# Rework of the start-up path (first-group loads, a second PSUM bank, key zeroing) and respacing of the attention stages, with the output staging moved to other buffers

A Trainium2 kernel in raw Bass, reviewed for correctness before it was run.

## The reference

~~~python
import numpy as np
import jax
import jax.numpy as jnp
def _softmax(x, axis=-1):
    return jax.nn.softmax(x, axis=axis)
def _gelu(x):
    return jax.nn.gelu(x, approximate=True)
def _silu(x):
    return jax.nn.silu(x)
def _sigmoid(x):
    return jax.nn.sigmoid(x)
def _layernorm(x, axis=-1, eps=1e-05):
    m = jnp.mean(x, axis=axis, keepdims=True)
    v = jnp.var(x, axis=axis, keepdims=True)
    return (x - m) / jnp.sqrt(v + eps)
def _scatter_add(tgt, idx, src, axis=0):
    return tgt.at[idx].add(src)
def _segment_sum(src, seg, n):
    return jax.ops.segment_sum(src, seg, n)
kernel_name = 'mk_cond_resid_d2_seqx_r2_36115d'
def setup_inputs(seed: int=0):
    np.random.seed(seed)
    _w = jnp.asarray
    def _rec_inputs():
        import jax
        import jax.numpy as jnp
        _rk = jax.random.key(seed)
        x = -7.109e-05 + 0.9999 * jax.random.normal(jax.random.fold_in(_rk, 1), (32, 128, 1024), jnp.float32)
        _lenS = 128 - jax.random.randint(jax.random.fold_in(_rk, 7), (32,), 0, max(1, 128 // 4) + 1, jnp.int32)
        _lenS2 = 128 - jax.random.randint(jax.random.fold_in(_rk, 8), (32,), 0, max(1, 128 // 4) + 1, jnp.int32)
        itok_B_1_198 = jax.random.randint(jax.random.fold_in(_rk, 11), (32,), 1, 199, jnp.int32)
        cond_1 = jax.random.uniform(jax.random.fold_in(_rk, 12), (32, 1), jnp.float32, 0.0, 1.37214)
        return (x, itok_B_1_198, cond_1)
    x, itok_B_1_198, cond_1 = _rec_inputs()
    def _L0_cond_setup():
        import jax, jax.numpy as jnp
        import numpy as np
        B, C, T = (128, 128, 1024)
        S, D = (200, 128)
        key = jax.random.key(seed)
        k1, k2, k3 = jax.random.split(key, 3)
        x = jax.random.normal(k1, (B, C, T), dtype=jnp.float32)
        conditions = jax.random.randint(k2, (B,), 0, S, dtype=jnp.int64)
        weights = jax.random.normal(k3, (S, C, D), dtype=jnp.float32) / jnp.sqrt(jnp.float32(C))
        return {'x': x, 'conditions': conditions, 'weights': weights}
    _L0_cond_all = _L0_cond_setup()
    _L0_cond_in = {k: v for k, v in _L0_cond_all.items() if k in ('weights',)}
    del _L0_cond_all
    def _L1_cond_setup():
        import jax, jax.numpy as jnp
        import numpy as np
        B, S, D_MODEL, NHEAD = (4, 1024, 1024, 16)
        HEAD_DIM = D_MODEL // NHEAD
        key = jax.random.key(seed)
        ks = jax.random.split(key, 6)
        scale = 1.0 / np.sqrt(D_MODEL)
        return {'hidden_states': jax.random.normal(ks[0], (B, S, D_MODEL), dtype=jnp.float32), 'attention_precision': jax.random.uniform(ks[1], (B, 1, 1), dtype=jnp.float32, minval=0.5, maxval=2.0), 'Wq': jax.random.normal(ks[2], (D_MODEL, D_MODEL), dtype=jnp.float32) * scale, 'Wk': jax.random.normal(ks[3], (D_MODEL, D_MODEL), dtype=jnp.float32) * scale, 'Wv': jax.random.normal(ks[4], (D_MODEL, D_MODEL), dtype=jnp.float32) * scale, 'Wo': jax.random.normal(ks[5], (D_MODEL, D_MODEL), dtype=jnp.float32) * scale}
    _L1_cond_all = _L1_cond_setup()
    _L1_cond_in = {k: v for k, v in _L1_cond_all.items() if k in ('Wq', 'Wk', 'Wv', 'Wo')}
    del _L1_cond_all
    return {'x': x, 'itok_B_1_198': itok_B_1_198, 'cond_1': cond_1, 'L0_cond_weights': _L0_cond_in['weights'], 'L1_cond_Wq': _L1_cond_in['Wq'], 'L1_cond_Wk': _L1_cond_in['Wk'], 'L1_cond_Wv': _L1_cond_in['Wv'], 'L1_cond_Wo': _L1_cond_in['Wo']}
def reference(x, itok_B_1_198, cond_1, L0_cond_weights, L1_cond_Wq, L1_cond_Wk, L1_cond_Wv, L1_cond_Wo):
    import jax
    import jax.numpy as jnp
    def _L0_cond_ref(x, conditions, weights):
        import jax, jax.numpy as jnp
        import numpy as np
        B, C, T = (128, 128, 1024)
        S, D = (200, 128)
        w = weights[conditions]
        return jnp.einsum('bct,bcd->bdt', x, w)
    def _L1_cond_ref(hidden_states, attention_precision, Wq, Wk, Wv, Wo):
        import jax, jax.numpy as jnp
        import numpy as np
        B, S, D_MODEL, NHEAD = (4, 1024, 1024, 16)
        HEAD_DIM = D_MODEL // NHEAD
        b, s, _ = hidden_states.shape
        def proj(x, W):
            y = jnp.einsum('bsd,ed->bse', x, W)
            return y.reshape(b, s, NHEAD, HEAD_DIM).transpose(0, 2, 1, 3)
        q = proj(hidden_states, Wq)
        k = proj(hidden_states, Wk)
        v = proj(hidden_states, Wv)
        beta = jnp.minimum(attention_precision, 4.0)[:, None]
        q = q * beta
        scores = jnp.einsum('bhqd,bhkd->bhqk', q, k) / np.sqrt(HEAD_DIM)
        causal = jnp.tril(jnp.ones((s, s), dtype=bool))
        scores = jnp.where(causal, scores, jnp.finfo(scores.dtype).min)
        attn = jax.nn.softmax(scores, axis=-1)
        out = jnp.einsum('bhqk,bhkd->bhqd', attn, v)
        out = out.transpose(0, 2, 1, 3).reshape(b, s, D_MODEL)
        return jnp.einsum('bsd,ed->bse', out, Wo)
    x = x + _L0_cond_ref(x, itok_B_1_198, L0_cond_weights)
    x = x + _L1_cond_ref(x, cond_1[:, None, :], L1_cond_Wq, L1_cond_Wk, L1_cond_Wv, L1_cond_Wo)
    return x
_drawn_inputs = setup_inputs
def setup_inputs(seed=0):
    import zlib
    import numpy as np
    out = dict(_drawn_inputs(seed))
    spreads = {}
    factors = {}
    for name, (base, spread) in spreads.items():
        noise = np.random.default_rng([zlib.crc32(name.encode()), seed]).standard_normal(out[name].shape)
        drawn = base * np.exp(spread * noise) if base else spread * noise
        out[name] = jnp.asarray(drawn.astype(out[name].dtype))
    for name, factor in factors.items():
        out[name] = (out[name] * factor).astype(out[name].dtype)
    return out
~~~

## The kernel before

This version passed the check below.

~~~python
from contextlib import ExitStack
import numpy as np
import concourse.bass as bass
from concourse import mybir
B, S, D, H, HD = 32, 128, 1024, 16, 64
GB = 4
NG = B // GB
T = GB * S
DC = D // 128
NC = 4
NW = 200
NEG = -3.0e38
def cond_attention(nc, x, idx, cond, w0, wq, wk, wv, wo, mask_d, ident_d, out):
    f32, f32r, i32 = mybir.dt.float32, mybir.dt.float32r, mybir.dt.int32
    ACT, ALU, AX = mybir.ActivationFunctionType, mybir.AluOpType, mybir.AxisListType.X
    pe, act, dve, pool, sp = nc.tensor, nc.scalar, nc.vector, nc.gpsimd, nc.sync
    x1_d = nc.dram_tensor("x1_scratch", [B, 128, D], f32).ap()
    xt_d = nc.dram_tensor("xt_scratch", [NG, 128, DC * T], f32).ap()
    at_d = nc.dram_tensor("at_scratch", [NG, 128, DC * T], f32).ap()
    ctx = ExitStack()
    with ctx:
        def sb(name, shape, dt=f32):
            return ctx.enter_context(nc.sbuf_tensor("t_" + name, shape, dt))
        def pb(name):
            return ctx.enter_context(nc.psum_tensor("p_" + name, [128, 512], f32))
        def sem(name):
            return ctx.enter_context(nc.semaphore(name))
        WH = [sb(f"WH{n}", [128, DC, 512], f32r) for n in range(3)]
        WL = [sb(f"WL{n}", [128, DC, 512], f32r) for n in range(3)]
        XH = sb("XH", [128, DC, T], f32r)
        XL = sb("XL", [128, DC, T], f32r)
        XS = sb("XS", [128, DC, T])
        VH = sb("VH", [128, GB, 512], f32r)
        VL = sb("VL", [128, GB, 512], f32r)
        QH = sb("QH", [128, T], f32r)
        QL = sb("QL", [128, T], f32r)
        KH = sb("KH", [128, GB, 256], f32r)
        KL = sb("KL", [128, GB, 256], f32r)
        xr = [sb(f"xr{n}", [128, D]) for n in range(2)]
        xh = sb("xh", [128, 512], f32r)
        xl = sb("xl", [128, 512], f32r)
        wr = [sb(f"wr{n}", [128, 128]) for n in range(2)]
        wh = sb("wh", [128, 128], f32r)
        wl = sb("wl", [128, 128], f32r)
        WR = [sb(f"WR{n}", [128, 512]) for n in range(3)]
        SS = [sb(f"SS{n}", [128, 2, 128]) for n in range(2)]
        PP = [sb(f"PP{n}", [128, 2, 128]) for n in range(4)]
        PTH = [sb(f"PTH{n}", [128, 2, 128], f32r) for n in range(2)]
        PTL = [sb(f"PTL{n}", [128, 2, 128], f32r) for n in range(2)]
        AT = [sb(f"AT{n}", [128, T]) for n in range(2)]
        mask = sb("mask", [128, 128])
        ident = sb("ident", [128, 128])
        beta = sb("beta", [128, B])
        ix = sb("ix", [1, B], i32)
        ix2 = sb("ix2", [1, B], i32)
        st = sb("st", [128, GB, 8])
        PJ = [pb("PJ0"), pb("PJ1")]
        SC = [pb("SC0"), pb("SC1")]
        PT = [pb("PT0"), pb("PT1")]
        PV = pb("PV")
        LP = pb("LP")
        class Count:
            def __init__(self, name):
                self.sem, self.n = sem(name), 0
            def done(self, ins, by=1):
                ins.then_inc(self.sem, by)
                self.n += by
                return (self.sem, self.n)
        c_pe, c_act, c_dve = Count("pe_done"), Count("act_done"), Count("dve_done")
        waited = {}
        def wait(eng, *marks):
            for m in marks:
                if m is None:
                    continue
                key = (id(eng), id(m[0]))
                if waited.get(key, 0) < m[1]:
                    waited[key] = m[1]
                    eng.wait_ge(m[0], m[1])
        def PE(ins):
            return c_pe.done(ins)
        def A(ins):
            return c_act.done(ins)
        def V(ins):
            return c_dve.done(ins)
        l_xs = Count("load_xs")
        l_x = [Count(f"load_x{n}") for n in range(2)]
        l_w = [Count(f"load_w{n}") for n in range(2)]
        l_xsb = [Count(f"load_xs_b{b}") for b in range(GB)]
        l_wr = [Count(f"load_wr{n}") for n in range(3)]
        l_c = [Count(f"load_c{n}") for n in range(4)]
        l_x1 = [Count(f"load_x1_{n}") for n in range(2)]
        s_xt = Count("store_xt")
        s_x1 = [Count(f"store_x1_{n}") for n in range(2)]
        s_at = [Count(f"store_at{n}") for n in range(2)]
        s_out = [Count(f"store_out{n}") for n in range(2)]
        def split(dst_h, dst_l, src, src_ready, dst_free, later=1):
            free = list(dst_free)
            wait(act, *src_ready, *free)
            ms = [A(act.activation(dst_h, src, ACT.Copy))]
            def low():
                wait(dve, *src_ready, *free, ms[0])
                ms.append(V(dve.tensor_tensor(dst_l, src, dst_h.bitcast(f32), ALU.subtract)))
            if later:
                at(place[0] + later, low)
            else:
                low()
            return ms
        m_mask = l_c[0].done(sp.dma_start(mask[:], mask_d), 16)
        m_ident = l_c[1].done(sp.dma_start(ident[:], ident_d), 16)
        m_ix = l_c[2].done(sp.dma_start(ix[:], idx), 16)
        m_b = l_c[3].done(sp.dma_start(beta[:], cond.to_broadcast([128, B])), 16)
        wait(dve, m_ix)
        m = V(dve.tensor_scalar(ix2[:], ix[:], 0, NW, ALU.is_lt, ALU.mult))
        wait(dve, m)
        m = V(dve.tensor_tensor(ix[:], ix[:], ix2[:], ALU.add))
        wait(dve, m)
        m_ix = V(dve.tensor_scalar(ix2[:], ix[:], 0, NW - 1, ALU.max, ALU.min))
        wait(dve, m_b)
        m_beta = V(dve.tensor_scalar(beta[:], beta[:], 4.0, None, ALU.min))
        m_kz = V(dve.memset(KH[:].bitcast(f32), 0.0))
        m_kz = V(dve.memset(KL[:].bitcast(f32), 0.0))
        free_wr = [[], [], []]
        w_ready = [[None] * DC for _ in range(3)]
        w_free = [[] for _ in range(3)]
        n_wr = [0]
        def load_weight(slot, src, half, d):
            n = n_wr[0] % 3
            n_wr[0] += 1
            wait(sp, *free_wr[n])
            loaded = l_wr[n].done(sp.dma_start(WR[n][:], src[d * 128:(d + 1) * 128, half * 512:(half + 1) * 512]), 16)
            def finish():
                ms = split(WH[slot][:, d, :], WL[slot][:, d, :], WR[n][:], [loaded], w_free[slot])
                free_wr[n] = ms
                w_ready[slot][d] = ms
            return finish
        todo = []
        place = [0]
        order = [0]
        def at(p, stage):
            order[0] += 1
            todo.append((max(p, place[0]), order[0], stage))
        def hook():
            place[0] += 1
            while True:
                ready = [t for t in todo if t[0] <= place[0]]
                if not ready:
                    return
                t = min(ready)
                todo.remove(t)
                t[2]()
        def weights_at(p, slot, src, half, every=2, lag=3):
            for d in range(DC):
                def start(d=d, p=p):
                    fin = load_weight(slot, src, half, d)
                    at(p + every * d + lag, fin)
                at(p + every * d, start)
        x_free, w0_free = [[], []], [[], []]
        h_free, wh_free, lp_free = [[]], [[]], [[]]
        xs_free = [[] for _ in range(GB)]
        xs_ready = [[] for _ in range(GB)]
        def layer0(g, b, load_p, p, offsets=(3, 4, 6, 8, 11)):
            bb, z = g * GB + b, b % 2
            xb, wb = xr[z], wr[z]
            box = {"x1": [None, None]}
            def load():
                wait(sp, *x_free[z])
                box["x"] = l_x[z].done(sp.dma_start(xb[:], x[bb]), 16)
                wait(sp, m_ix, *w0_free[z])
                r = sp.value_load(ix2[0:1, bb:bb + 1], min_val=0, max_val=NW - 1)
                box["w"] = l_w[z].done(sp.dma_start(wb[:], w0[bass.ds(r, 1), :, :].rearrange("o c d -> (o c) d")), 16)
            def split_w():
                box["ws"] = split(wh[:], wl[:], wb[:], [box["w"]], wh_free[0])
                w0_free[z] = box["ws"]
                split_x(0)
            def split_x(h):
                box["xs"] = split(xh[:], xl[:], xb[:, h * 512:(h + 1) * 512], [box["x"]], h_free[0])
            def half_a(h):
                c = slice(h * 512, (h + 1) * 512)
                wait(pe, *box["ws"], *box["xs"], *lp_free[0])
                pe.matmul(LP[:], wh[:], xh[:], start=True, stop=False)
                pe.matmul(LP[:], wh[:], xl[:], start=False, stop=False)
                mm = PE(pe.matmul(LP[:], wl[:], xh[:], start=False, stop=True))
                h_free[0] = [mm]
                wait(dve, mm)
                box["x1"][h] = V(dve.tensor_tensor(xb[:, c], LP[:], xb[:, c], ALU.add))
                lp_free[0] = [box["x1"][h]]
                if h == 1:
                    wh_free[0] = [mm]
                    wait(sp, *box["x1"])
                    box["st"] = s_x1[z].done(sp.dma_start(x1_d[bb], xb[:]), 16)
            def half_b(h):
                wait(pe, box["x1"][h], m_ident)
                for k in range(4):
                    t = h * 4 + k
                    mm = pe.transpose(LP[:, k * 128:(k + 1) * 128], xb[:, t * 128:(t + 1) * 128], ident[:])
                mm = PE(mm)
                wait(act, mm, *xs_free[b])
                ev = A(act.activation(XS[:, h * 4:h * 4 + 4, b * 128:(b + 1) * 128],
                                      LP[:].rearrange("p (k s) -> p k s", k=4), ACT.Copy))
                lp_free[0] = [ev]
                xs_ready[b].append(ev)
                if h == 1:
                    x_free[z] = [mm, box["st"]]
                    if b == GB - 1:
                        wait(sp, *[m for r in xs_ready for m in r])
                        st_xt.append(s_xt.done(sp.dma_start(xt_d[g], XS[:].rearrange("p d t -> p (d t)")), 16))
            at(load_p, load)
            at(p, split_w)
            at(p + offsets[0], lambda: half_a(0))
            at(p + offsets[1], lambda: split_x(1))
            at(p + offsets[2], lambda: half_b(0))
            at(p + offsets[3], lambda: half_a(1))
            at(p + offsets[4], lambda: half_b(1))
        st_xt = []
        x_ready = [[None] * GB for _ in range(DC)]
        def split_xt(d, free):
            ready = [m for r in xs_ready for m in r]
            ms = split(XH[:, d, :], XL[:, d, :], XS[:, d, :], ready, free)
            for b in range(GB):
                x_ready[d][b] = ms
            return ms
        def split_xt_batch(b, free, later=1):
            cols = slice(b * 128, (b + 1) * 128)
            ms = split(XH[:, :, cols], XL[:, :, cols], XS[:, :, cols], xs_ready[b], free, later)
            for d in range(DC):
                x_ready[d][b] = ms
            return ms
        def reload_xs(src, g, marks, extra=()):
            wait(sp, *marks, *extra)
            m = l_xs.done(sp.dma_start(XS[:].rearrange("p d t -> p (d t)"), src[g]), 16)
            for b in range(GB):
                xs_ready[b][:] = [m]
        nblk = [0]
        pj_free = [[], []]
        def block(lhs, rhs, ready):
            n = nblk[0] % 2
            nblk[0] += 1
            wait(pe, *pj_free[n])
            for d in range(DC):
                wait(pe, *ready(d))
                (lh, ll), (rh, rl) = lhs(d), rhs(d)
                pe.matmul(PJ[n][:], lh, rh, start=(d == 0), stop=False)
                pe.matmul(PJ[n][:], lh, rl, start=False, stop=False)
                mm = pe.matmul(PJ[n][:], ll, rh, start=False, stop=(d == DC - 1))
                if d == DC - 1:
                    mm = PE(mm)
                hook()
            return n, mm
        v_ready, v_free = [None] * GB, [[] for _ in range(GB)]
        q_ready, k_ready = [None], [None]
        q_free, k_free = [[]], [[]]
        def row_block(slot, b):
            cols = slice(b * 128, (b + 1) * 128)
            return block(lambda d: (XH[:, d, cols], XL[:, d, cols]),
                         lambda d: (WH[slot][:, d, :], WL[slot][:, d, :]),
                         lambda d: [*w_ready[slot][d], *x_ready[d][b]])
        def col_block(slot, c):
            cols = slice(c * 128, (c + 1) * 128)
            return block(lambda d: (WH[slot][:, d, cols], WL[slot][:, d, cols]),
                         lambda d: (XH[:, d, :], XL[:, d, :]),
                         lambda d: [*w_ready[slot][d], *[m for b in range(GB) for m in x_ready[d][b]]])
        def v_block(b, later):
            n, mm = row_block(2, b)
            w_free[2] = [mm]
            def empty():
                v_ready[b] = split(VH[:, b, :], VL[:, b, :], PJ[n][:], [mm], v_free[b])
                pj_free[n] = v_ready[b]
            if later:
                at(place[0] + later, empty)
            else:
                empty()
        def q_empty(g, n, mm):
            w_free[0] = [mm]
            wait(dve, mm, m_beta)
            pj = PJ[n][:].rearrange("p (b s) -> p b s", b=GB)
            sc = V(dve.tensor_tensor(pj, pj, beta[:, g * GB:(g + 1) * GB].unsqueeze(2).to_broadcast([128, GB, 128]), ALU.mult))
            q_ready[0] = split(QH[:], QL[:], PJ[n][:], [sc], q_free[0])
            pj_free[n] = q_ready[0]
        def k_empty(n, mm):
            w_free[1] = [mm]
            pj = PJ[n][:].rearrange("p (b s) -> p b s", b=GB)
            free = list(k_free[0])
            wait(act, mm, m_kz, *free)
            parts = [(slice(64 * h, 64 * h + 64), slice(128 * h, 128 * h + 128)) for h in range(2)]
            ms = [A(act.activation(KH[r, :, k], pj[r], ACT.Copy)) for r, k in parts]
            def low():
                wait(dve, mm, *free)
                for h, (r, k) in enumerate(parts):
                    wait(dve, ms[h])
                    ms.append(V(dve.tensor_tensor(KL[r, :, k], pj[r], KH[r, :, k].bitcast(f32), ALU.subtract)))
            at(place[0] + 1, low)
            k_ready[0] = ms
            pj_free[n] = ms
        def last_blocks(g, c):
            banks = [nblk[0] % 2, (nblk[0] + 1) % 2]
            nblk[0] += 2
            cols = slice(c * 128, (c + 1) * 128)
            def step(slot, d):
                n = banks[slot]
                if d == 0:
                    wait(pe, *pj_free[n])
                wait(pe, *w_ready[slot][d], *[m for b in range(GB) for m in x_ready[d][b]])
                lh, ll, rh, rl = WH[slot][:, d, cols], WL[slot][:, d, cols], XH[:, d, :], XL[:, d, :]
                pe.matmul(PJ[n][:], lh, rh, start=(d == 0), stop=False)
                pe.matmul(PJ[n][:], lh, rl, start=False, stop=False)
                mm = pe.matmul(PJ[n][:], ll, rh, start=False, stop=(d == DC - 1))
                if slot == 1:
                    mm = PE(mm)
                    split_xt(d, [mm])
                elif d == DC - 1:
                    mm = PE(mm)
                hook()
                return mm
            for i in range(DC + 2):
                if i < DC:
                    mm = step(0, i)
                    if i == DC - 1:
                        q_empty(g, banks[0], mm)
                if i >= 2:
                    mm = step(1, i - 2)
            k_empty(banks[1], mm)
        sc_free, pt_free = [[], []], [[], []]
        pv_free = [[]]
        ss_free, pp_free, pth_free = [[], []], [[] for _ in range(GB)], [[], []]
        at_free = [[], []]
        n_at = [0]
        at_done = [[] for _ in range(NG)]
        def attention(g, ph, c, p0, places=(0, 2, 4, 5), lags=(2, 4, 5, 8)):
            an = n_at[0] % 2
            n_at[0] += 1
            ev = []
            def unit(u):
                z, o = u % 2, (u % 2) * 256
                box = {}
                bank = SC[z]
                def scores():
                    cols = slice(u * 128, (u + 1) * 128)
                    wait(pe, *q_ready[0], *k_ready[0], *sc_free[z])
                    pe.matmul(bank[:, 0:256], QH[:, cols], KH[:, u, :], start=True, stop=False)
                    pe.matmul(bank[:, 0:256], QH[:, cols], KL[:, u, :], start=False, stop=False)
                    mm = PE(pe.matmul(bank[:, 0:256], QL[:, cols], KH[:, u, :], start=False, stop=True))
                    if u == GB - 1:
                        q_free[0], k_free[0] = [mm], [mm]
                    wait(dve, mm, m_mask, *ss_free[z])
                    ms = V(dve.scalar_tensor_tensor(
                        out=SS[z][:], in0=bank[:, 0:256].rearrange("p (h k) -> p h k", h=2), scalar=HD ** -0.5,
                        in1=mask[:].unsqueeze(1).to_broadcast([128, 2, 128]), op0=ALU.mult, op1=ALU.add))
                    sc_free[z] = [ms]
                    wait(dve, ms)
                    mx = V(dve.tensor_reduce(st[:, u, 0:2], SS[z][:], AX, ALU.max, negate=True))
                    box["mx"] = mx
                def exps():
                    wait(act, box["mx"], *pp_free[u])
                    for h in range(2):
                        me = A(act.activation(PP[u][:, h, :], SS[z][:, h, :], ACT.Exp, bias=st[:, u, h:h + 1],
                                              scale=1.0, accum_out=st[:, u, 2 + h:3 + h]))
                    ss_free[z] = [me]
                    box["e"] = me
                def norm():
                    wait(dve, box["e"])
                    m = V(dve.reciprocal(st[:, u, 4:6], st[:, u, 2:4]))
                    wait(dve, m)
                    box["n"] = V(dve.tensor_tensor(PP[u][:], PP[u][:],
                                                   st[:, u, 4:6].unsqueeze(2).to_broadcast([128, 2, 128]), ALU.mult))
                def turn():
                    wait(pe, box["n"], m_ident, *pt_free[z])
                    pe.transpose(PT[z][:, 0:128], PP[u][:, 0, :], ident[:])
                    mm = PE(pe.transpose(PT[z][:, 128:256], PP[u][:, 1, :], ident[:]))
                    pp_free[u] = [mm]
                    pt = PT[z][:, 0:256].rearrange("p (h k) -> p h k", h=2)
                    box["p"] = split(PTH[z][:], PTL[z][:], pt, [mm], pth_free[z])
                    pt_free[z] = box["p"]
                def values():
                    cc = slice(c * 128, (c + 1) * 128)
                    wait(pe, *box["p"], *v_ready[u], *pv_free[0])
                    out_ = PV[:, o:o + 256]
                    pe.matmul(out_, VH[:, u, cc], PTH[z][:].rearrange("p h k -> p (h k)"), start=True, stop=False)
                    pe.matmul(out_, VH[:, u, cc], PTL[z][:].rearrange("p h k -> p (h k)"), start=False, stop=False)
                    mm = PE(pe.matmul(out_, VL[:, u, cc], PTH[z][:].rearrange("p h k -> p (h k)"), start=False, stop=True))
                    pth_free[z] = [mm]
                    v_free[u] = [mm]
                    if u % 2:
                        pv = PV[:].rearrange("p (u h k) -> p u h k", u=2, h=2)
                        dst = AT[an][:].rearrange("p (b s) -> p b s", b=GB)[:, u - 1:u + 1, :]
                        wait(act, mm, *at_free[an])
                        e0 = A(act.activation(dst[0:64], pv[0:64, :, 0, :], ACT.Copy))
                        wait(dve, mm, *at_free[an])
                        e1 = V(dve.tensor_copy(dst[64:128], pv[64:128, :, 1, :]))
                        ev.extend([e0, e1])
                        pv_free[0] = [e0, e1]
                    if u == GB - 1:
                        wait(sp, *ev)
                        j = ph * NC + c
                        m = s_at[an].done(sp.dma_start(at_d[g][:, j * T:(j + 1) * T], AT[an][:]), 16)
                        at_free[an] = [m]
                        at_done[g].append(m)
                p = p0 + places[u]
                at(p, scores)
                at(p + lags[0], exps)
                at(p + lags[1], norm)
                at(p + lags[2], turn)
                at(p + lags[3], values)
            for u in range(GB):
                unit(u)
        FIRST = 8
        layer0(0, 0, 0, 1, offsets=(2, 3, 4, 6, 7))
        weights_at(1, 2, wv, 0, every=1, lag=1)
        for b in range(1, GB):
            layer0(0, b, 1 if b == 1 else 8 * b, FIRST + 8 * b - 8, offsets=(2, 3, 4, 6, 8))
        weights_at(FIRST + 4, 0, wq, 0)
        weights_at(FIRST + 21, 1, wk, 0)
        while place[0] < FIRST:
            hook()
        for ph in range(2):
            for g in range(NG):
                first, last = ph == 0 and g == 0, g == NG - 1
                base = place[0]
                xs_read = [m for d in range(DC) for m in (x_ready[d][0] or ())]
                if ph == 0 and not last:
                    if not first:
                        for b in range(GB):
                            xs_free[b] = xs_read + st_xt[-1:]
                            xs_ready[b][:] = []
                            layer0(g + 1, b, base + 2 + 18 * b, base + 8 + 18 * b)
                elif ph == 0:
                    reload_xs(xt_d, 0, xs_read, st_xt)
                elif not last:
                    reload_xs(xt_d, g + 1, xs_read)
                else:
                    reload_xs(at_d, 0, xs_read, at_done[0])
                for b in range(GB):
                    if first:
                        xs_free[b] = split_xt_batch(b, [], later=0)
                    v_block(b, 4 if b == 0 and not first else 0)
                if first:
                    for b in range(GB):
                        xs_free[b] = [*xs_free[b], *st_xt]
                        xs_ready[b][:] = []
                        layer0(1, b, place[0] + 1 + 12 * b, place[0] + 3 + 12 * b, offsets=(3, 4, 6, 8, 10))
                if last:
                    weights_at(place[0] + 2, 2, *((wv, 1) if ph == 0 else (wo, 0)))
                for c in range(NC - 1):
                    n, mm = col_block(0, c)
                    q_empty(g, n, mm)
                    n, mm = col_block(1, c)
                    k_empty(n, mm)
                    attention(g, ph, c, place[0] + 3)
                last_blocks(g, NC - 1)
                attention(g, ph, NC - 1, place[0] + 3)
                if last:
                    weights_at(place[0] + 2, 0, *((wq, 1) if ph == 0 else (wo, 1)))
                if last and ph == 0:
                    weights_at(place[0] + 18, 1, wk, 1)
        x1_free = [x_free[0], x_free[1]]
        o_free = [[], []]
        n_out = 0
        xs_read = [m for d in range(DC) for m in x_ready[d][0]]
        stored_x1 = [(c.sem, c.n) for c in s_x1]
        def xs_batch(g, b, marks):
            wait(sp, *marks, *at_done[g])
            cols = slice(b * 128, (b + 1) * 128)
            src = at_d[g].rearrange("p (d t) -> p d t", d=DC)[:, :, cols]
            xs_ready[b][:] = [l_xsb[b].done(sp.dma_start(XS[:, :, cols], src), 16)]
        for b in range(GB):
            xs_batch(1, b, xs_read)
        for g in range(NG):
            turns = [(b, h) for b in range(GB) for h in range(2)]
            if g == 0:
                turns.sort(key=lambda t: t[1])
            for b, half in turns:
                bb, slot = g * GB + b, (2, 0)[half]
                i = n_out % 2
                n_out += 1
                cols = slice(half * 512, (half + 1) * 512)
                wait(sp, *x1_free[i], *stored_x1)
                loaded = l_x1[i].done(sp.dma_start(xr[i][:, 0:512], x1_d[bb][:, cols]), 16)
                n, mm = row_block(slot, b)
                wait(dve, mm, loaded, *(o_free[i] or at_free[i]))
                ev = V(dve.tensor_tensor(AT[i][:], PJ[n][:], xr[i][:, 0:512], ALU.add))
                pj_free[n], x1_free[i] = [ev], [ev]
                wait(sp, ev)
                o_free[i] = [s_out[i].done(sp.dma_start(out[bb][:, cols], AT[i][:]), 16)]
                if half == 1 and g + 1 < NG:
                    ms = split_xt_batch(b, [mm])
                    if g + 2 < NG:
                        at(place[0] + 2, lambda g=g, b=b, ms=ms: xs_batch(g + 2, b, ms))
        for c in [*s_out, *s_at, *s_x1, s_xt]:
            wait(sp, (c.sem, c.n))
_OUT = ((B, S, D), "float32")
def kernel(x, itok_B_1_198, cond_1, L0_cond_weights, L1_cond_Wq, L1_cond_Wk, L1_cond_Wv, L1_cond_Wo):
    import concourse.bacc as bacc
    from concourse.bass_utils import run_bass_kernel_spmd
    f = np.float32
    rows = np.arange(128)
    arrays = {
        "x": np.ascontiguousarray(x),
        "idx": np.ascontiguousarray(itok_B_1_198).reshape(1, B),
        "cond": np.ascontiguousarray(cond_1).reshape(1, B),
        "w0": np.ascontiguousarray(L0_cond_weights),
        "wq": np.ascontiguousarray(np.asarray(L1_cond_Wq).T),
        "wk": np.ascontiguousarray(np.asarray(L1_cond_Wk).T),
        "wv": np.ascontiguousarray(np.asarray(L1_cond_Wv).T),
        "wo": np.ascontiguousarray(np.asarray(L1_cond_Wo).T),
        "mask": np.where(rows[None, :] <= rows[:, None], f(0), f(NEG)).astype(f),
        "ident": np.eye(128, dtype=f),
    }
    nc = bacc.Bacc("TRN2", target_bir_lowering=False, num_devices=1)
    args = [nc.dram_tensor(n, a.shape, mybir.dt.from_np(a.dtype), kind="ExternalInput").ap() for n, a in arrays.items()]
    out = nc.dram_tensor("out", _OUT[0], mybir.dt.from_np(np.dtype(_OUT[1])), kind="ExternalOutput").ap()
    cond_attention(nc, *args, out)
    r = run_bass_kernel_spmd(nc, [arrays], core_ids=[0])
    return r.results[0]["out"]
~~~

## The change

The change shortens the start and evens out engine load in the steady state. The first group's `x` is loaded straight into its slice of `XS`, its two halves alternate between banks `LP` and `PV`, and the key zeroing moves from VectorE to GpSimd. Attention units are spaced more widely, the query evacuation is deferred four steps to match, and one PSUM copy moves from VectorE to ScalarE. Final sums are staged in the idle upper halves of `xr`, so they no longer wait for the `AT` buffers.

~~~diff
--- before.py
+++ after.py
@@ -116,10 +116,11 @@
         wait(dve, m)
         m_ix = V(dve.tensor_scalar(ix2[:], ix[:], 0, NW - 1, ALU.max, ALU.min))
         wait(dve, m_b)
         m_beta = V(dve.tensor_scalar(beta[:], beta[:], 4.0, None, ALU.min))
-        m_kz = V(dve.memset(KH[:].bitcast(f32), 0.0))
-        m_kz = V(dve.memset(KL[:].bitcast(f32), 0.0))
+        c_kz = Count("keys_zeroed")
+        m_kz = c_kz.done(pool.memset(KH[:].bitcast(f32), 0.0))
+        m_kz = c_kz.done(pool.memset(KL[:].bitcast(f32), 0.0))
         free_wr = [[], [], []]
         w_ready = [[None] * DC for _ in range(3)]
         w_free = [[] for _ in range(3)]
         n_wr = [0]
@@ -153,65 +154,83 @@
                 def start(d=d, p=p):
                     fin = load_weight(slot, src, half, d)
                     at(p + every * d + lag, fin)
                 at(p + every * d, start)
+        pv_free = [[]]
         x_free, w0_free = [[], []], [[], []]
         h_free, wh_free, lp_free = [[]], [[]], [[]]
         xs_free = [[] for _ in range(GB)]
         xs_ready = [[] for _ in range(GB)]
-        def layer0(g, b, load_p, p, offsets=(3, 4, 6, 8, 11)):
+        def layer0(g, b, load_p, p, offsets=(3, 4, 6, 8, 11), start=False):
             bb, z = g * GB + b, b % 2
             xb, wb = xr[z], wr[z]
+            tok = slice(b * 128, (b + 1) * 128)
             box = {"x1": [None, None]}
+            banks = (LP, PV) if start else (LP, LP)
+            free_of = (lp_free, pv_free) if start else (lp_free, lp_free)
+            def x_half(h):
+                if start:
+                    return XS[:, h * 4:h * 4 + 4, tok]
+                return xb[:, h * 512:(h + 1) * 512].rearrange("p (k s) -> p k s", k=4)
+            def four(tile):
+                return tile.rearrange("p (k s) -> p k s", k=4)
             def load():
-                wait(sp, *x_free[z])
-                box["x"] = l_x[z].done(sp.dma_start(xb[:], x[bb]), 16)
+                if start:
+                    box["x"] = l_x0[b].done(sp.dma_start(XS[:, :, tok], x[bb].rearrange("p (d s) -> p d s", d=DC)), 16)
+                else:
+                    wait(sp, *x_free[z])
+                    box["x"] = l_x[z].done(sp.dma_start(xb[:], x[bb]), 16)
+                    load_w()
+            def load_w():
                 wait(sp, m_ix, *w0_free[z])
                 r = sp.value_load(ix2[0:1, bb:bb + 1], min_val=0, max_val=NW - 1)
                 box["w"] = l_w[z].done(sp.dma_start(wb[:], w0[bass.ds(r, 1), :, :].rearrange("o c d -> (o c) d")), 16)
             def split_w():
                 box["ws"] = split(wh[:], wl[:], wb[:], [box["w"]], wh_free[0])
                 w0_free[z] = box["ws"]
                 split_x(0)
             def split_x(h):
-                box["xs"] = split(xh[:], xl[:], xb[:, h * 512:(h + 1) * 512], [box["x"]], h_free[0])
+                box["xs"] = split(four(xh[:]), four(xl[:]), x_half(h), [box["x"]], h_free[0])
             def half_a(h):
-                c = slice(h * 512, (h + 1) * 512)
-                wait(pe, *box["ws"], *box["xs"], *lp_free[0])
-                pe.matmul(LP[:], wh[:], xh[:], start=True, stop=False)
-                pe.matmul(LP[:], wh[:], xl[:], start=False, stop=False)
-                mm = PE(pe.matmul(LP[:], wl[:], xh[:], start=False, stop=True))
+                bank = banks[h]
+                wait(pe, *box["ws"], *box["xs"], *free_of[h][0])
+                pe.matmul(bank[:], wh[:], xh[:], start=True, stop=False)
+                pe.matmul(bank[:], wh[:], xl[:], start=False, stop=False)
+                mm = PE(pe.matmul(bank[:], wl[:], xh[:], start=False, stop=True))
                 h_free[0] = [mm]
-                wait(dve, mm)
-                box["x1"][h] = V(dve.tensor_tensor(xb[:, c], LP[:], xb[:, c], ALU.add))
-                lp_free[0] = [box["x1"][h]]
+                wait(dve, mm, *(x_free[z] if start else ()))
+                box["x1"][h] = V(dve.tensor_tensor(four(xb[:, h * 512:(h + 1) * 512]), four(bank[:]), x_half(h), ALU.add))
+                free_of[h][0] = [box["x1"][h]]
                 if h == 1:
                     wh_free[0] = [mm]
                     wait(sp, *box["x1"])
                     box["st"] = s_x1[z].done(sp.dma_start(x1_d[bb], xb[:]), 16)
             def half_b(h):
+                bank = banks[h]
                 wait(pe, box["x1"][h], m_ident)
                 for k in range(4):
                     t = h * 4 + k
-                    mm = pe.transpose(LP[:, k * 128:(k + 1) * 128], xb[:, t * 128:(t + 1) * 128], ident[:])
+                    mm = pe.transpose(bank[:, k * 128:(k + 1) * 128], xb[:, t * 128:(t + 1) * 128], ident[:])
                 mm = PE(mm)
                 wait(act, mm, *xs_free[b])
-                ev = A(act.activation(XS[:, h * 4:h * 4 + 4, b * 128:(b + 1) * 128],
-                                      LP[:].rearrange("p (k s) -> p k s", k=4), ACT.Copy))
-                lp_free[0] = [ev]
+                ev = A(act.activation(XS[:, h * 4:h * 4 + 4, tok], four(bank[:]), ACT.Copy))
+                free_of[h][0] = [ev]
                 xs_ready[b].append(ev)
                 if h == 1:
                     x_free[z] = [mm, box["st"]]
                     if b == GB - 1:
                         wait(sp, *[m for r in xs_ready for m in r])
                         st_xt.append(s_xt.done(sp.dma_start(xt_d[g], XS[:].rearrange("p d t -> p (d t)")), 16))
+            if start:
+                at(load_p if b < 2 else 4 * b + 4, load_w)
             at(load_p, load)
             at(p, split_w)
             at(p + offsets[0], lambda: half_a(0))
             at(p + offsets[1], lambda: split_x(1))
             at(p + offsets[2], lambda: half_b(0))
             at(p + offsets[3], lambda: half_a(1))
             at(p + offsets[4], lambda: half_b(1))
+        l_x0 = [Count(f"load_x0_{b}") for b in range(GB)]
         st_xt = []
         x_ready = [[None] * GB for _ in range(DC)]
         def split_xt(d, free):
             ready = [m for r in xs_ready for m in r]
@@ -268,10 +287,12 @@
             if later:
                 at(place[0] + later, empty)
             else:
                 empty()
-        def q_empty(g, n, mm):
+        def q_empty(g, n, mm, later=0):
             w_free[0] = [mm]
+            at(place[0] + later, lambda: q_empty_now(g, n, mm)) if later else q_empty_now(g, n, mm)
+        def q_empty_now(g, n, mm):
             wait(dve, mm, m_beta)
             pj = PJ[n][:].rearrange("p (b s) -> p b s", b=GB)
             sc = V(dve.tensor_tensor(pj, pj, beta[:, g * GB:(g + 1) * GB].unsqueeze(2).to_broadcast([128, GB, 128]), ALU.mult))
             q_ready[0] = split(QH[:], QL[:], PJ[n][:], [sc], q_free[0])
@@ -283,9 +304,9 @@
             wait(act, mm, m_kz, *free)
             parts = [(slice(64 * h, 64 * h + 64), slice(128 * h, 128 * h + 128)) for h in range(2)]
             ms = [A(act.activation(KH[r, :, k], pj[r], ACT.Copy)) for r, k in parts]
             def low():
-                wait(dve, mm, *free)
+                wait(dve, mm, m_kz, *free)
                 for h, (r, k) in enumerate(parts):
                     wait(dve, ms[h])
                     ms.append(V(dve.tensor_tensor(KL[r, :, k], pj[r], KH[r, :, k].bitcast(f32), ALU.subtract)))
             at(place[0] + 1, low)
@@ -319,14 +340,13 @@
                 if i >= 2:
                     mm = step(1, i - 2)
             k_empty(banks[1], mm)
         sc_free, pt_free = [[], []], [[], []]
-        pv_free = [[]]
         ss_free, pp_free, pth_free = [[], []], [[] for _ in range(GB)], [[], []]
         at_free = [[], []]
         n_at = [0]
         at_done = [[] for _ in range(NG)]
-        def attention(g, ph, c, p0, places=(0, 2, 4, 5), lags=(2, 4, 5, 8)):
+        def attention(g, ph, c, p0, places=(0, 3, 6, 8), lags=(2, 4, 5, 8)):
             an = n_at[0] % 2
             n_at[0] += 1
             ev = []
             def unit(u):
@@ -383,10 +403,9 @@
                         pv = PV[:].rearrange("p (u h k) -> p u h k", u=2, h=2)
                         dst = AT[an][:].rearrange("p (b s) -> p b s", b=GB)[:, u - 1:u + 1, :]
                         wait(act, mm, *at_free[an])
                         e0 = A(act.activation(dst[0:64], pv[0:64, :, 0, :], ACT.Copy))
-                        wait(dve, mm, *at_free[an])
-                        e1 = V(dve.tensor_copy(dst[64:128], pv[64:128, :, 1, :]))
+                        e1 = A(act.activation(dst[64:128], pv[64:128, :, 1, :], ACT.Copy))
                         ev.extend([e0, e1])
                         pv_free[0] = [e0, e1]
                     if u == GB - 1:
                         wait(sp, *ev)
@@ -402,12 +421,12 @@
                 at(p + lags[3], values)
             for u in range(GB):
                 unit(u)
         FIRST = 8
-        layer0(0, 0, 0, 1, offsets=(2, 3, 4, 6, 7))
+        layer0(0, 0, 0, 1, offsets=(2, 2, 4, 4, 5), start=True)
         weights_at(1, 2, wv, 0, every=1, lag=1)
         for b in range(1, GB):
-            layer0(0, b, 1 if b == 1 else 8 * b, FIRST + 8 * b - 8, offsets=(2, 3, 4, 6, 8))
+            layer0(0, b, b if b == 1 else 2 + 2 * b, FIRST + 8 * b - 8, offsets=(2, 3, 4, 6, 8), start=True)
         weights_at(FIRST + 4, 0, wq, 0)
         weights_at(FIRST + 21, 1, wk, 0)
         while place[0] < FIRST:
             hook()
@@ -440,9 +459,9 @@
                 if last:
                     weights_at(place[0] + 2, 2, *((wv, 1) if ph == 0 else (wo, 0)))
                 for c in range(NC - 1):
                     n, mm = col_block(0, c)
-                    q_empty(g, n, mm)
+                    q_empty(g, n, mm, 4)
                     n, mm = col_block(1, c)
                     k_empty(n, mm)
                     attention(g, ph, c, place[0] + 3)
                 last_blocks(g, NC - 1)
@@ -451,9 +470,9 @@
                     weights_at(place[0] + 2, 0, *((wq, 1) if ph == 0 else (wo, 1)))
                 if last and ph == 0:
                     weights_at(place[0] + 18, 1, wk, 1)
         x1_free = [x_free[0], x_free[1]]
-        o_free = [[], []]
+        o_free = [x_free[0], x_free[1]]
         n_out = 0
         xs_read = [m for d in range(DC) for m in x_ready[d][0]]
         stored_x1 = [(c.sem, c.n) for c in s_x1]
         def xs_batch(g, b, marks):
@@ -474,13 +493,13 @@
                 cols = slice(half * 512, (half + 1) * 512)
                 wait(sp, *x1_free[i], *stored_x1)
                 loaded = l_x1[i].done(sp.dma_start(xr[i][:, 0:512], x1_d[bb][:, cols]), 16)
                 n, mm = row_block(slot, b)
-                wait(dve, mm, loaded, *(o_free[i] or at_free[i]))
-                ev = V(dve.tensor_tensor(AT[i][:], PJ[n][:], xr[i][:, 0:512], ALU.add))
+                wait(dve, mm, loaded, *o_free[i])
+                ev = V(dve.tensor_tensor(xr[i][:, 512:1024], PJ[n][:], xr[i][:, 0:512], ALU.add))
                 pj_free[n], x1_free[i] = [ev], [ev]
                 wait(sp, ev)
-                o_free[i] = [s_out[i].done(sp.dma_start(out[bb][:, cols], AT[i][:]), 16)]
+                o_free[i] = [s_out[i].done(sp.dma_start(out[bb][:, cols], xr[i][:, 512:1024]), 16)]
                 if half == 1 and g + 1 < NG:
                     ms = split_xt_batch(b, [mm])
                     if g + 2 < NG:
                         at(place[0] + 2, lambda g=g, b=b, ms=ms: xs_batch(g + 2, b, ms))
~~~

## The check

The check is the build for the chip, then a run in the instruction-level simulator with its race detector on. The run must end, and the outputs must be finite and agree with the reference within bounds. The ways it can end:

A. it passes
B. a data race: two accesses to the same memory (SBUF, PSUM or DRAM) that nothing orders, a PSUM bank conflict among them
C. a semaphore race: a wait that different increments can meet, or an increment or clear that is not ordered with a wait and can change what the wait sees
D. deadlock or hang: instructions wait on each other for ever, whether the build finds the cycle, the simulator stops, or the run times out
E. NaN or inf turns up in an output or on the way
F. wrong values: finite, but they differ from the reference by more than the check allows
G. a read of memory that was never written or still holds another tile's data, or an access out of bounds
H. the build refuses the kernel: no space, an operand or instruction that the hardware rules do not allow, or a check of the builder such as low-precision accumulation
I. the chip stops the program with an error

## The review, before the run

Every `wait` names a mark that has already been emitted, and each engine runs in order. Emission order is therefore a valid execution order, so a wait cycle cannot form. The real risk is a free list read before its last reader was emitted, so the stage places matter.

**Queries (least trusted place).** Let P be the place after a key block. Scores are now emitted at P+3, P+6, P+9 and P+11, and unit 3 sets `q_free` and `k_free`. The next query block ends at P+8. An immediate evacuation there would overwrite `QH` before units 2 and 3 read it.
- `q_empty(g, n, mm, 4)` moves the evacuation to P+12, one step after the last score.
- `last_blocks` still calls `q_empty` with no delay. Its interleaved steps have made 13 hooks by `i == DC - 1`, so this lands at P+13.
- Keys are overwritten from P+16.
- `pj_free[n]` is now set four hooks late, with the low part at five. Bank n is next used eight hooks after the query block, so the list is complete.

**Values.** Each `values` stage runs at score + 8, so the four land at +11, +14, +17 and +19. In the next group `v_block(0)` empties at +12 and the others at +16, +24 and +32. Every `v_free[b]` already holds the last reader. The margin for b=0 is one step.

**Rotating buffers.**
- `PTH`/`PTL`: turns are at 8, 11, 14, 16. Unit 2 follows values 0 (11) and unit 3 follows values 1 (14).
- `SS`: unit 2 at 9 follows exps 0 at 5. Unit 3 at 11 follows exps 1 at 8.
- `PV`: values 2 at 17 follows the evacuation at 14. Both copies are now on ScalarE after `wait(act, mm, *at_free[an])`, and the store waits on `ev`.

**First group in `XS`.** Each batch slice gets one DMA on its own `l_x0[b]`, with no earlier user.
- Raw half h is read by the ScalarE split, the VectorE low part and the VectorE add.
- The transposed result overwrites it after `wait(act, mm, *xs_free[b])`. That transpose waited on `box["x1"][h]`, and the add followed a matmul that waited on both split marks. All readers are ordered.
- The layout `p (d s) -> p d s` matches the `four(...)` views used for `xh` and the bank.
- Batch 0 stages run at 1, 3, 3, 5, 5, 6. The order number runs `half_a(0)` before `split_x(1)` replaces `box["xs"]`. Low parts are at 2 and 4. `xs_ready[0]` is complete before place 8.
- Batch 1 finishes inside the hook for place 16, just before its `split_xt_batch`.

**`xr` and `wr`.** The add now writes `xb`, guarded by `wait(dve, mm, *(x_free[z] if start else ()))`. Batch 2 adds at 18, after batch 0 set `x_free` at 6. Batch 3 adds at 26, after batch 1 at 16. `x_free` includes the `x1` store, so the `s_x1` increments stay ordered. Weight loads for batches 2 and 3 at 12 and 16 follow the splits at 1 and 8, low parts included.

**`PV` as a layer-0 bank.** `pv_free` is one shared list, now created once above `layer0`, and the old rebinding is removed. Each matmul waits `*free_of[h][0]`. The transpose waits on the add and the next user waits on `ev`. Layer-0 use of `PV` ends at place 32, before the first attention.

**Key zeroing.** Two memsets each add 1, and every wait is for 2. `k_empty` waits on ScalarE and `low` now waits `m_kz` on VectorE. TensorE follows both through `k_ready`.

**Output staging.** Writes go to `xr[i][:, 512:1024]` after `o_free[i]`, first `x_free` and then the store. Loads use columns 0–511, so they are disjoint. The late `AT` writes at +19 no longer share a buffer with the output.

**Build and numerics.** No new SBUF or PSUM; five more semaphores. The add has one PSUM input. GpSimd touches SBUF only. The arithmetic is unchanged.

Chances: A 91%, B 4%, C 1%, D 1%, E 0.5%, F 1%, G 0.5%, H 1%, I 0%.

Forecast: A

## The result

The version passed the check.

## An earlier try

An earlier version of this change failed with a data race:

~~~text
RaceCondition: Single-core race (core 0)
WRITE(t_AT1) without proper synchronization with prior op READ(t_AT1) that updates store_out1 to 16, but this WRITE only waited on store_out1 >= 0. The prior op is SDMA packets on HWDGE queue of SP (qSPDynamicHW) engines 0,1,2,3,4,5,6,7,8,9,10,11,12,13,14,15 (#251 on engine 0).
Prior Instruction I-17106 :  SP DMACopy wait:S[dve_done]>=1961 out=[dt.float32@out_set+131072:[[1024, 128], [1, 512]]] in=[dt.float32@t_AT1_set:[[512, 128], [1, 512]]] queue=qSPDynamicHW mode=Copy oob_is_err=True cce_op=AluOpType.bypass single_packet=False ant_dge_precooked=True  update:S[store_out1]+=16
Current Instruction I-17136 : ACT Activation wait:S[pe_done]>=1202 out=[dt.float32@t_AT1_set+256:[[512, 64], [1, 256]]] in=[dt.float32@p_PV_set:[[512, 64], [256, 2], [1, 128]], 0, 1, 0] func=ActivationFunctionType.Copy  update:S[act_done]++1
~~~

From that version to this one:

~~~diff
--- before.py
+++ after.py
@@ -117,8 +117,9 @@
         m_ix = V(dve.tensor_scalar(ix2[:], ix[:], 0, NW - 1, ALU.max, ALU.min))
         wait(dve, m_b)
         m_beta = V(dve.tensor_scalar(beta[:], beta[:], 4.0, None, ALU.min))
-        m_kz = V(dve.memset(KH[:].bitcast(f32), 0.0))
-        m_kz = V(dve.memset(KL[:].bitcast(f32), 0.0))
+        c_kz = Count("keys_zeroed")
+        m_kz = c_kz.done(pool.memset(KH[:].bitcast(f32), 0.0))
+        m_kz = c_kz.done(pool.memset(KL[:].bitcast(f32), 0.0))
         free_wr = [[], [], []]
         w_ready = [[None] * DC for _ in range(3)]
         w_free = [[] for _ in range(3)]
@@ -154,17 +155,32 @@
                     fin = load_weight(slot, src, half, d)
                     at(p + every * d + lag, fin)
                 at(p + every * d, start)
+        pv_free = [[]]
         x_free, w0_free = [[], []], [[], []]
         h_free, wh_free, lp_free = [[]], [[]], [[]]
         xs_free = [[] for _ in range(GB)]
         xs_ready = [[] for _ in range(GB)]
-        def layer0(g, b, load_p, p, offsets=(3, 4, 6, 8, 11)):
+        def layer0(g, b, load_p, p, offsets=(3, 4, 6, 8, 11), start=False):
             bb, z = g * GB + b, b % 2
             xb, wb = xr[z], wr[z]
+            tok = slice(b * 128, (b + 1) * 128)
             box = {"x1": [None, None]}
+            banks = (LP, PV) if start else (LP, LP)
+            free_of = (lp_free, pv_free) if start else (lp_free, lp_free)
+            def x_half(h):
+                if start:
+                    return XS[:, h * 4:h * 4 + 4, tok]
+                return xb[:, h * 512:(h + 1) * 512].rearrange("p (k s) -> p k s", k=4)
+            def four(tile):
+                return tile.rearrange("p (k s) -> p k s", k=4)
             def load():
-                wait(sp, *x_free[z])
-                box["x"] = l_x[z].done(sp.dma_start(xb[:], x[bb]), 16)
+                if start:
+                    box["x"] = l_x0[b].done(sp.dma_start(XS[:, :, tok], x[bb].rearrange("p (d s) -> p d s", d=DC)), 16)
+                else:
+                    wait(sp, *x_free[z])
+                    box["x"] = l_x[z].done(sp.dma_start(xb[:], x[bb]), 16)
+                    load_w()
+            def load_w():
                 wait(sp, m_ix, *w0_free[z])
                 r = sp.value_load(ix2[0:1, bb:bb + 1], min_val=0, max_val=NW - 1)
                 box["w"] = l_w[z].done(sp.dma_start(wb[:], w0[bass.ds(r, 1), :, :].rearrange("o c d -> (o c) d")), 16)
@@ -173,37 +189,39 @@
                 w0_free[z] = box["ws"]
                 split_x(0)
             def split_x(h):
-                box["xs"] = split(xh[:], xl[:], xb[:, h * 512:(h + 1) * 512], [box["x"]], h_free[0])
+                box["xs"] = split(four(xh[:]), four(xl[:]), x_half(h), [box["x"]], h_free[0])
             def half_a(h):
-                c = slice(h * 512, (h + 1) * 512)
-                wait(pe, *box["ws"], *box["xs"], *lp_free[0])
-                pe.matmul(LP[:], wh[:], xh[:], start=True, stop=False)
-                pe.matmul(LP[:], wh[:], xl[:], start=False, stop=False)
-                mm = PE(pe.matmul(LP[:], wl[:], xh[:], start=False, stop=True))
+                bank = banks[h]
+                wait(pe, *box["ws"], *box["xs"], *free_of[h][0])
+                pe.matmul(bank[:], wh[:], xh[:], start=True, stop=False)
+                pe.matmul(bank[:], wh[:], xl[:], start=False, stop=False)
+                mm = PE(pe.matmul(bank[:], wl[:], xh[:], start=False, stop=True))
                 h_free[0] = [mm]
-                wait(dve, mm)
-                box["x1"][h] = V(dve.tensor_tensor(xb[:, c], LP[:], xb[:, c], ALU.add))
-                lp_free[0] = [box["x1"][h]]
+                wait(dve, mm, *(x_free[z] if start else ()))
+                box["x1"][h] = V(dve.tensor_tensor(four(xb[:, h * 512:(h + 1) * 512]), four(bank[:]), x_half(h), ALU.add))
+                free_of[h][0] = [box["x1"][h]]
                 if h == 1:
                     wh_free[0] = [mm]
                     wait(sp, *box["x1"])
                     box["st"] = s_x1[z].done(sp.dma_start(x1_d[bb], xb[:]), 16)
             def half_b(h):
+                bank = banks[h]
                 wait(pe, box["x1"][h], m_ident)
                 for k in range(4):
                     t = h * 4 + k
-                    mm = pe.transpose(LP[:, k * 128:(k + 1) * 128], xb[:, t * 128:(t + 1) * 128], ident[:])
+                    mm = pe.transpose(bank[:, k * 128:(k + 1) * 128], xb[:, t * 128:(t + 1) * 128], ident[:])
                 mm = PE(mm)
                 wait(act, mm, *xs_free[b])
-                ev = A(act.activation(XS[:, h * 4:h * 4 + 4, b * 128:(b + 1) * 128],
-                                      LP[:].rearrange("p (k s) -> p k s", k=4), ACT.Copy))
-                lp_free[0] = [ev]
+                ev = A(act.activation(XS[:, h * 4:h * 4 + 4, tok], four(bank[:]), ACT.Copy))
+                free_of[h][0] = [ev]
                 xs_ready[b].append(ev)
                 if h == 1:
                     x_free[z] = [mm, box["st"]]
                     if b == GB - 1:
                         wait(sp, *[m for r in xs_ready for m in r])
                         st_xt.append(s_xt.done(sp.dma_start(xt_d[g], XS[:].rearrange("p d t -> p (d t)")), 16))
+            if start:
+                at(load_p if b < 2 else 4 * b + 4, load_w)
             at(load_p, load)
             at(p, split_w)
             at(p + offsets[0], lambda: half_a(0))
@@ -211,6 +229,7 @@
             at(p + offsets[2], lambda: half_b(0))
             at(p + offsets[3], lambda: half_a(1))
             at(p + offsets[4], lambda: half_b(1))
+        l_x0 = [Count(f"load_x0_{b}") for b in range(GB)]
         st_xt = []
         x_ready = [[None] * GB for _ in range(DC)]
         def split_xt(d, free):
@@ -286,7 +305,7 @@
             parts = [(slice(64 * h, 64 * h + 64), slice(128 * h, 128 * h + 128)) for h in range(2)]
             ms = [A(act.activation(KH[r, :, k], pj[r], ACT.Copy)) for r, k in parts]
             def low():
-                wait(dve, mm, *free)
+                wait(dve, mm, m_kz, *free)
                 for h, (r, k) in enumerate(parts):
                     wait(dve, ms[h])
                     ms.append(V(dve.tensor_tensor(KL[r, :, k], pj[r], KH[r, :, k].bitcast(f32), ALU.subtract)))
@@ -322,7 +341,6 @@
                     mm = step(1, i - 2)
             k_empty(banks[1], mm)
         sc_free, pt_free = [[], []], [[], []]
-        pv_free = [[]]
         ss_free, pp_free, pth_free = [[], []], [[] for _ in range(GB)], [[], []]
         at_free = [[], []]
         n_at = [0]
@@ -404,10 +422,10 @@
             for u in range(GB):
                 unit(u)
         FIRST = 8
-        layer0(0, 0, 0, 1, offsets=(2, 3, 4, 6, 7))
+        layer0(0, 0, 0, 1, offsets=(2, 2, 4, 4, 5), start=True)
         weights_at(1, 2, wv, 0, every=1, lag=1)
         for b in range(1, GB):
-            layer0(0, b, 1 if b == 1 else 8 * b, FIRST + 8 * b - 8, offsets=(2, 3, 4, 6, 8))
+            layer0(0, b, b if b == 1 else 2 + 2 * b, FIRST + 8 * b - 8, offsets=(2, 3, 4, 6, 8), start=True)
         weights_at(FIRST + 4, 0, wq, 0)
         weights_at(FIRST + 21, 1, wk, 0)
         while place[0] < FIRST:
@@ -453,7 +471,7 @@
                 if last and ph == 0:
                     weights_at(place[0] + 18, 1, wk, 1)
         x1_free = [x_free[0], x_free[1]]
-        o_free = [[], []]
+        o_free = [x_free[0], x_free[1]]
         n_out = 0
         xs_read = [m for d in range(DC) for m in x_ready[d][0]]
         stored_x1 = [(c.sem, c.n) for c in s_x1]
@@ -476,11 +494,11 @@
                 wait(sp, *x1_free[i], *stored_x1)
                 loaded = l_x1[i].done(sp.dma_start(xr[i][:, 0:512], x1_d[bb][:, cols]), 16)
                 n, mm = row_block(slot, b)
-                wait(dve, mm, loaded, *(o_free[i] or at_free[i]))
-                ev = V(dve.tensor_tensor(AT[i][:], PJ[n][:], xr[i][:, 0:512], ALU.add))
+                wait(dve, mm, loaded, *o_free[i])
+                ev = V(dve.tensor_tensor(xr[i][:, 512:1024], PJ[n][:], xr[i][:, 0:512], ALU.add))
                 pj_free[n], x1_free[i] = [ev], [ev]
                 wait(sp, ev)
-                o_free[i] = [s_out[i].done(sp.dma_start(out[bb][:, cols], AT[i][:]), 16)]
+                o_free[i] = [s_out[i].done(sp.dma_start(out[bb][:, cols], xr[i][:, 512:1024]), 16)]
                 if half == 1 and g + 1 < NG:
                     ms = split_xt_batch(b, [mm])
                     if g + 2 < NG:
~~~

## Which parts matter

Each of these was run through the same check:

- the change without its part at lines 444 to 482 (from `q_empty(g, n, mm)`) of the kernel before: failed with a data race ("RaceCondition: Single-core race (core 0) / WRITE(t_AT1) without proper synchronization with prior op READ(t_AT1) that updates store_out1 to 16, but this WRITE only waited on store_out1 >= 0. The prior op is SDMA packets on HWDGE queue of SP (qSPDynamicHW) engines 0,1,2,3,4,5,6,7,8,9,10,11,12,13,14,15 (#251 on engine 0). / Prior Instruction I-17054 :  SP DMACopy wait:S[dve_done]>=1959 out=[dt.float32@out_set+131072:[[1024, 128], [1, 512]]] in=[dt.float32@t_AT1_set:[[512, 128], [1, 512]]] queue=qSPDynamicHW mode=Copy oob_is_err=True cce_op=AluOpType.bypass")

## Why

**Output staging is the part that the runs decide.** The last attention call is number 63 counting from 0 (2 phases, 8 groups, 4 calls each), so `an` is 1 and its result goes to `AT[1]`. Call the place at that call P.
- With the old `places=(0, 2, 4, 5)`, the last `values` stage falls at P+3+5+8 = P+16. With `places=(0, 3, 6, 8)` it falls at P+19.
- Each output trip makes 8 hooks, so the second trip emits its add just after P+16. In the kernel before, the last evacuation had only just been emitted. `*(o_free[i] or at_free[i])` therefore found its store, with no step to spare.
- With the wider spacing and the old staging, that add finds an older store mark in `at_free[1]`. The stage at P+19 then writes `AT[1]` knowing only `at_free[an]`, which never receives output marks.

The earlier try had the spacing, the deferred query evacuation and both copies on ScalarE, but still staged in `AT`. It failed exactly there. The store named is `out_set+131072`, which is batch 1, first half, and so the second output trip. The write is at `t_AT1_set+256`, the slice for units 2 and 3, and it "only waited on store_out1 >= 0".

Leaving out lines 444 to 482 brings back the same race. Its store waits on `dve_done` 1959 instead of 1961, which fits the two memsets having left VectorE.

The new line `ev = V(dve.tensor_tensor(xr[i][:, 512:1024], PJ[n][:], xr[i][:, 0:512], ALU.add))` removes the sharing. `o_free = [x_free[0], x_free[1]]` orders the first writes after the layer-0 transposes and `x1` stores. Later trips wait for the previous output store from the same buffer. The loads touch only columns 0 to 511.

**Queries.** Scores come at P+3, P+6, P+9 and P+11, counted from each attention call, and the next query block ends at P+8. `q_empty(g, n, mm, 4)` moves the overwrite to P+12. In `last_blocks` 13 hooks have passed before the undelayed call. Without the 4, units 2 and 3 would wait on the new `q_ready[0]` and meet old keys.

By the code that would give wrong values in an orderly program: the old reads precede the block's `mm` on TensorE, and the late low part follows unit 2's VectorE work. This was not run alone. The left-out run removed the delay together with the staging, and it stopped at the `AT` race.

**Values.** Unit 0 reads `VH` at P+11, and the next group's `v_block(0)` empties at P+12, so `v_free[0]` is current by one step. Dropping the 4 in `v_block(b, 4 if b == 0 and not first else 0)` would put the emptying at P+8, ahead of unit 0's read of that slice at P+11 (not run).

**Start path.** `XS` holds raw `x`, then its own transposed sum. The evacuation waits for the transpose, which waits on `box["x1"][h]`. That add follows a matmul that waited on both split marks, so every reader of the raw half is done. Since the load no longer passes through `xr`, the reuse of `xb` is guarded directly by `wait(dve, mm, *(x_free[z] if start else ()))`. Dropping it would leave the adds of batches 2 and 3 without a direct wait for the earlier `x1` store (not run).

**Key zeroing.** The memsets now run on another engine. `wait(dve, mm, m_kz, *free)` now states the order directly. The wait on `ms[h]` also carries it, since ScalarE waited on `m_kz` before making that mark.

The runs do not isolate the start path, the key zeroing or the query delay. For those, only the pass and the code speak.

## On a chip

The pass does not show that the shorter start or the wider spacing saves time, since no timing is shown. The Trainium skill's page "SBUF — State Buffer" says GpSimd and a VectorE instruction in a 2-port mode share a port pair that one engine holds for a whole instruction, so the moved memsets may block, or wait for, such VectorE work. A VectorE instruction with two SBUF inputs contends with GpSimd reads, not with a memset that only writes. What the ordering itself would do on silicon rests on the simulator run and the code; no chip run is shown.

## The review in hindsight

The forecast was right. The deciding step was to turn stage places into numbers and compare each late reader with the next overwrite: queries at +11 against +12, values at +11 against +12, and keys from +16. The same kind of count, made for `AT`, separates the passing version from the failing try.

The review also named the hazard that the runs exposed: "The late `AT` writes at +19 no longer share a buffer with the output." It closed that in one sentence under output staging and gave its lowest trust to the queries. It did not count that the second output trip adds at P+16, nor that the last attention call lands on `AT[1]`. So it did not show that the staging move is required by the new spacing, rather than an independent improvement. The conclusion is unaffected, because it did check the new buffer: the first `x_free`, then the store, and disjoint columns.

## What to carry to other kernels

When software-pipeline stages are moved later, recount where the last call's stages fall, past the end of the main loop and into the epilogue. For a buffer borrowed there, check that its earlier owner has emitted its last write and its store before the borrower writes. A shared free list alone would not have been enough here: units 0 and 1 are evacuated to `AT[1]` at P+14 and stored at P+19, so the add at P+16 would still overwrite them. If the epilogue keeps its own marks, as `o_free` did beside `at_free`, a stage that slips past the epilogue's first use may be unordered against it. Moving an operation to another engine also means finding each ordering that it needs and checking which wait now carries it.
